# Gather stage: a third row-loaded edge group, and a reordered tail for the last-edge bookkeeping

A Trainium2 kernel in raw Bass, reviewed for correctness before it was run.

## The reference

~~~python
import numpy as np
import jax
import jax.numpy as jnp
def _softmax(x, axis=-1):
    return jax.nn.softmax(x, axis=axis)
def _gelu(x):
    return jax.nn.gelu(x, approximate=True)
def _silu(x):
    return jax.nn.silu(x)
def _sigmoid(x):
    return jax.nn.sigmoid(x)
def _layernorm(x, axis=-1, eps=1e-05):
    m = jnp.mean(x, axis=axis, keepdims=True)
    v = jnp.var(x, axis=axis, keepdims=True)
    return (x - m) / jnp.sqrt(v + eps)
def _scatter_add(tgt, idx, src, axis=0):
    return tgt.at[idx].add(src)
def _segment_sum(src, seg, n):
    return jax.ops.segment_sum(src, seg, n)
kernel_name = 'mk_gps_d2_gnn_r16_5f9f5f'
def setup_inputs(seed: int=0):
    np.random.seed(seed)
    _w = jnp.asarray
    def _rec_inputs():
        import jax
        import jax.numpy as jnp
        _gk = jax.random.key(seed)
        x = -0.0003713 + 1 * jax.random.normal(jax.random.fold_in(_gk, 1), (6250, 256), jnp.float32)
        src = jax.random.randint(jax.random.fold_in(_gk, 2), (100000,), 0, 6250, jnp.int32)
        dst = jnp.minimum((6250 * jax.random.uniform(jax.random.fold_in(_gk, 3), (100000,)) ** 2.0).astype(jnp.int32), 99999)
        _o = jnp.argsort(dst, stable=True)
        src = src[_o]
        dst = dst[_o]
        return (x, src, dst)
    x, src, dst = _rec_inputs()
    def _L0_gnn_setup():
        import jax, jax.numpy as jnp
        import numpy as np
        N_NODES = 3125
        key = jax.random.key(seed)
        k1, k2, k3 = jax.random.split(key, 3)
        x = jax.random.normal(k1, (N_NODES, 256), dtype=jnp.float32)
        W = jax.random.normal(k2, (256, 256), dtype=jnp.float32) * (1.0 / np.sqrt(256))
        edge_index = jax.random.randint(k3, (2, 100000), 0, N_NODES, dtype=jnp.int64)
        return {'x': x, 'W': W, 'edge_index': edge_index}
    _L0_gnn_all = _L0_gnn_setup()
    _L0_gnn_in = {k: v for k, v in _L0_gnn_all.items() if k in ('W',)}
    del _L0_gnn_all
    def _L0_mix_setup():
        import jax, jax.numpy as jnp
        import numpy as np
        HEADS = 4
        DIM_HEAD = 32
        key = jax.random.key(seed)
        k1, k2, k3 = jax.random.split(key, 3)
        B, L, D = (16, 512, 256)
        hidden = HEADS * DIM_HEAD
        x = jax.random.normal(k1, (B, L, D), dtype=jnp.float32)
        W_qkv = jax.random.normal(k2, (D, 3 * hidden), dtype=jnp.float32) * D ** (-0.5)
        W_out = jax.random.normal(k3, (hidden, D), dtype=jnp.float32) * hidden ** (-0.5)
        b_out = jnp.zeros((D,), dtype=jnp.float32)
        return {'x': x, 'W_qkv': W_qkv, 'W_out': W_out, 'b_out': b_out}
    _L0_mix_all = _L0_mix_setup()
    _L0_mix_in = {k: v for k, v in _L0_mix_all.items() if k in ('W_qkv', 'W_out', 'b_out')}
    del _L0_mix_all
    def _L0_ffn_setup():
        import jax, jax.numpy as jnp
        import numpy as np
        B, S, H, F, E, K = (8, 256, 256, 512, 16, 2)
        EPS = 1e-05
        key = jax.random.key(seed)
        ks = jax.random.split(key, 9)
        sc = 0.02
        return {'x': jax.random.normal(ks[0], (B, S, H), dtype=jnp.float32), 'gate_w': jax.random.normal(ks[1], (H, E), dtype=jnp.float32) * sc, 'gate_b': jnp.zeros((E,), dtype=jnp.float32), 'w1': jax.random.normal(ks[2], (E, H, F), dtype=jnp.float32) * sc, 'b1': jnp.zeros((E, F), dtype=jnp.float32), 'w2': jax.random.normal(ks[3], (E, F, H), dtype=jnp.float32) * sc, 'b2': jnp.zeros((E, H), dtype=jnp.float32), 'gamma': jnp.ones((H,), dtype=jnp.float32), 'beta': jnp.zeros((H,), dtype=jnp.float32)}
    _L0_ffn_all = _L0_ffn_setup()
    _L0_ffn_in = {k: v for k, v in _L0_ffn_all.items() if k in ('gate_w', 'gate_b', 'w1', 'b1', 'w2', 'b2', 'gamma', 'beta')}
    del _L0_ffn_all
    def _L1_gnn_setup():
        import jax, jax.numpy as jnp
        import numpy as np
        N_NODES = 6250
        N_EDGES = 200000
        IN_FEATS = 256
        OUT_FEATS = 256
        key = jax.random.key(seed)
        k1, k2, k3, k4 = jax.random.split(key, 4)
        x = jax.random.normal(k1, (N_NODES, IN_FEATS), dtype=jnp.float32)
        edge_index = jax.random.randint(k2, (2, N_EDGES), 0, N_NODES, dtype=jnp.int64)
        bound = 1.0 / np.sqrt(2 * IN_FEATS)
        W = jax.random.uniform(k3, (OUT_FEATS, 2 * IN_FEATS), minval=-bound, maxval=bound, dtype=jnp.float32)
        b = jax.random.uniform(k4, (OUT_FEATS,), minval=-bound, maxval=bound, dtype=jnp.float32)
        return {'x': x, 'edge_index': edge_index, 'W': W, 'b': b}
    _L1_gnn_all = _L1_gnn_setup()
    _L1_gnn_in = {k: v for k, v in _L1_gnn_all.items() if k in ('W', 'b')}
    del _L1_gnn_all
    def _L1_mix_setup():
        import jax, jax.numpy as jnp
        import numpy as np
        D_MODEL = 256
        NHEAD = 8
        D_HEAD = D_MODEL // NHEAD
        DIM_FF = 1024
        B, L = (4, 1024)
        LN_EPS = 1e-05
        def _layernorm(x, g, b):
            mu = jnp.mean(x, axis=-1, keepdims=True)
            var = jnp.mean((x - mu) ** 2, axis=-1, keepdims=True)
            return (x - mu) * jax.lax.rsqrt(var + LN_EPS) * g + b
        def _phi(x):
            return jnp.where(x > 0, x + 1.0, jnp.exp(x))
        key = jax.random.key(seed)
        ks = jax.random.split(key, 16)
        s_in = 1.0 / np.sqrt(D_MODEL)
        s_ff = 1.0 / np.sqrt(DIM_FF)
        inp = {'x': jax.random.normal(ks[0], (B, L, D_MODEL), dtype=jnp.float32), 'Wq': jax.random.normal(ks[1], (D_MODEL, D_MODEL), dtype=jnp.float32) * s_in, 'bq': jnp.zeros((D_MODEL,), jnp.float32), 'Wk': jax.random.normal(ks[2], (D_MODEL, D_MODEL), dtype=jnp.float32) * s_in, 'bk': jnp.zeros((D_MODEL,), jnp.float32), 'Wv': jax.random.normal(ks[3], (D_MODEL, D_MODEL), dtype=jnp.float32) * s_in, 'bv': jnp.zeros((D_MODEL,), jnp.float32), 'Wo': jax.random.normal(ks[4], (D_MODEL, D_MODEL), dtype=jnp.float32) * s_in, 'bo': jnp.zeros((D_MODEL,), jnp.float32), 'W1': jax.random.normal(ks[5], (D_MODEL, DIM_FF), dtype=jnp.float32) * s_in, 'b1': jnp.zeros((DIM_FF,), jnp.float32), 'W2': jax.random.normal(ks[6], (DIM_FF, D_MODEL), dtype=jnp.float32) * s_ff, 'b2': jnp.zeros((D_MODEL,), jnp.float32), 'ln1_g': jnp.ones((D_MODEL,), jnp.float32), 'ln1_b': jnp.zeros((D_MODEL,), jnp.float32), 'ln2_g': jnp.ones((D_MODEL,), jnp.float32), 'ln2_b': jnp.zeros((D_MODEL,), jnp.float32)}
        return inp
    _L1_mix_all = _L1_mix_setup()
    _L1_mix_in = {k: v for k, v in _L1_mix_all.items() if k in ('Wq', 'bq', 'Wk', 'bk', 'Wv', 'bv', 'Wo', 'bo', 'W1', 'b1', 'W2', 'b2', 'ln1_g', 'ln1_b', 'ln2_g', 'ln2_b')}
    del _L1_mix_all
    def _L1_ffn_setup():
        import jax, jax.numpy as jnp
        import numpy as np
        B, S, D = (8, 256, 256)
        H = 4 * D
        CAPACITY = 0.5
        key = jax.random.key(seed)
        ks = jax.random.split(key, 6)
        x = jax.random.normal(ks[0], (B, S, D), dtype=jnp.float32)
        attention_mask = jnp.zeros((B, 1, 1, S), dtype=jnp.float32)
        wr = jax.random.normal(ks[1], (D, 1), dtype=jnp.float32) * 0.02
        br = jnp.zeros((1,), dtype=jnp.float32)
        w1 = jax.random.normal(ks[2], (D, H), dtype=jnp.float32) * 0.02
        b1 = jnp.zeros((H,), dtype=jnp.float32)
        w2 = jax.random.normal(ks[3], (H, D), dtype=jnp.float32) * 0.02
        b2 = jnp.zeros((D,), dtype=jnp.float32)
        return {'x': x, 'attention_mask': attention_mask, 'wr': wr, 'br': br, 'w1': w1, 'b1': b1, 'w2': w2, 'b2': b2}
    _L1_ffn_all = _L1_ffn_setup()
    _L1_ffn_in = {k: v for k, v in _L1_ffn_all.items() if k in ('attention_mask', 'wr', 'br', 'w1', 'b1', 'w2', 'b2')}
    del _L1_ffn_all
    return {'x': x, 'src': src, 'dst': dst, 'L0_gnn_W': _L0_gnn_in['W'], 'L0_mix_W_qkv': _L0_mix_in['W_qkv'], 'L0_mix_W_out': _L0_mix_in['W_out'], 'L0_mix_b_out': _L0_mix_in['b_out'], 'L0_ffn_gate_w': _L0_ffn_in['gate_w'], 'L0_ffn_gate_b': _L0_ffn_in['gate_b'], 'L0_ffn_w1': _L0_ffn_in['w1'], 'L0_ffn_b1': _L0_ffn_in['b1'], 'L0_ffn_w2': _L0_ffn_in['w2'], 'L0_ffn_b2': _L0_ffn_in['b2'], 'L0_ffn_gamma': _L0_ffn_in['gamma'], 'L0_ffn_beta': _L0_ffn_in['beta'], 'L1_gnn_W': _L1_gnn_in['W'], 'L1_gnn_b': _L1_gnn_in['b'], 'L1_mix_Wq': _L1_mix_in['Wq'], 'L1_mix_bq': _L1_mix_in['bq'], 'L1_mix_Wk': _L1_mix_in['Wk'], 'L1_mix_bk': _L1_mix_in['bk'], 'L1_mix_Wv': _L1_mix_in['Wv'], 'L1_mix_bv': _L1_mix_in['bv'], 'L1_mix_Wo': _L1_mix_in['Wo'], 'L1_mix_bo': _L1_mix_in['bo'], 'L1_mix_W1': _L1_mix_in['W1'], 'L1_mix_b1': _L1_mix_in['b1'], 'L1_mix_W2': _L1_mix_in['W2'], 'L1_mix_b2': _L1_mix_in['b2'], 'L1_mix_ln1_g': _L1_mix_in['ln1_g'], 'L1_mix_ln1_b': _L1_mix_in['ln1_b'], 'L1_mix_ln2_g': _L1_mix_in['ln2_g'], 'L1_mix_ln2_b': _L1_mix_in['ln2_b'], 'L1_ffn_attention_mask': _L1_ffn_in['attention_mask'], 'L1_ffn_wr': _L1_ffn_in['wr'], 'L1_ffn_br': _L1_ffn_in['br'], 'L1_ffn_w1': _L1_ffn_in['w1'], 'L1_ffn_b1': _L1_ffn_in['b1'], 'L1_ffn_w2': _L1_ffn_in['w2'], 'L1_ffn_b2': _L1_ffn_in['b2']}
def reference(x, src, dst, L0_gnn_W, L0_mix_W_qkv, L0_mix_W_out, L0_mix_b_out, L0_ffn_gate_w, L0_ffn_gate_b, L0_ffn_w1, L0_ffn_b1, L0_ffn_w2, L0_ffn_b2, L0_ffn_gamma, L0_ffn_beta, L1_gnn_W, L1_gnn_b, L1_mix_Wq, L1_mix_bq, L1_mix_Wk, L1_mix_bk, L1_mix_Wv, L1_mix_bv, L1_mix_Wo, L1_mix_bo, L1_mix_W1, L1_mix_b1, L1_mix_W2, L1_mix_b2, L1_mix_ln1_g, L1_mix_ln1_b, L1_mix_ln2_g, L1_mix_ln2_b, L1_ffn_attention_mask, L1_ffn_wr, L1_ffn_br, L1_ffn_w1, L1_ffn_b1, L1_ffn_w2, L1_ffn_b2):
    import jax
    import jax.numpy as jnp
    def _L0_gnn_ref(x, W, edge_index):
        import jax, jax.numpy as jnp
        import numpy as np
        N_NODES = 3125
        N = x.shape[0]
        src, dst = (edge_index[0], edge_index[1])
        h = x @ W
        deg = jax.ops.segment_sum(jnp.ones_like(dst, dtype=h.dtype), dst, num_segments=N)
        deg_inv_sqrt = jnp.where(deg > 0, jax.lax.rsqrt(jnp.maximum(deg, 1)), 0.0)
        norm = deg_inv_sqrt[src] * deg_inv_sqrt[dst]
        msgs = h[src] * norm[:, None]
        out = jax.ops.segment_sum(msgs, dst, num_segments=N)
        return out
    def _L0_mix_ref(x, W_qkv, W_out, b_out):
        import jax, jax.numpy as jnp
        import numpy as np
        HEADS = 4
        DIM_HEAD = 32
        B, L, D = x.shape
        scale = DIM_HEAD ** (-0.5)
        qkv = jnp.einsum('bld,df->blf', x, W_qkv)
        qkv = qkv.reshape(B, L, 3, HEADS, DIM_HEAD)
        q = jnp.transpose(qkv[:, :, 0], (0, 2, 1, 3)) * scale
        k = jax.nn.softmax(jnp.transpose(qkv[:, :, 1], (0, 2, 1, 3)), axis=2)
        v = jnp.transpose(qkv[:, :, 2], (0, 2, 1, 3))
        context = jnp.einsum('bhld,bhle->bhde', k, v)
        out = jnp.einsum('bhde,bhld->bhle', context, q)
        out = jnp.transpose(out, (0, 2, 1, 3)).reshape(B, L, HEADS * DIM_HEAD)
        return jnp.einsum('blf,fd->bld', out, W_out) + b_out
    def _L0_ffn_ref(x, gate_w, gate_b, w1, b1, w2, b2, gamma, beta):
        import jax, jax.numpy as jnp
        import numpy as np
        B, S, H, F, E, K = (8, 256, 256, 512, 16, 2)
        EPS = 1e-05
        gate_logits = x @ gate_w + gate_b
        topk_vals, topk_idx = jax.lax.top_k(gate_logits, K)
        topk_w = jax.nn.softmax(topk_vals, axis=-1)
        h = jax.nn.relu(jnp.einsum('bsh,ehf->bsef', x, w1) + b1)
        expert_out = jnp.einsum('bsef,efh->bseh', h, w2) + b2
        sel = jnp.take_along_axis(expert_out, topk_idx[:, :, :, None], axis=2)
        moe = jnp.sum(topk_w[..., None] * sel, axis=2)
        y = x + moe
        mu = jnp.mean(y, axis=-1, keepdims=True)
        var = jnp.var(y, axis=-1, keepdims=True)
        return (y - mu) / jnp.sqrt(var + EPS) * gamma + beta
    def _L1_gnn_ref(x, edge_index, W, b):
        import jax, jax.numpy as jnp
        import numpy as np
        N_NODES = 6250
        N_EDGES = 200000
        IN_FEATS = 256
        OUT_FEATS = 256
        dst, src = (edge_index[0], edge_index[1])
        agg = jnp.zeros_like(x).at[dst].set(x[src])
        h = jnp.concatenate((x, agg), axis=-1)
        return h @ W.T + b
    def _L1_mix_ref(x, Wq, bq, Wk, bk, Wv, bv, Wo, bo, W1, b1, W2, b2, ln1_g, ln1_b, ln2_g, ln2_b):
        import jax, jax.numpy as jnp
        import numpy as np
        D_MODEL = 256
        NHEAD = 8
        D_HEAD = D_MODEL // NHEAD
        DIM_FF = 1024
        B, L = (4, 1024)
        LN_EPS = 1e-05
        def _layernorm(x, g, b):
            mu = jnp.mean(x, axis=-1, keepdims=True)
            var = jnp.mean((x - mu) ** 2, axis=-1, keepdims=True)
            return (x - mu) * jax.lax.rsqrt(var + LN_EPS) * g + b
        def _phi(x):
            return jnp.where(x > 0, x + 1.0, jnp.exp(x))
        Bq, Lq, _ = x.shape
        q = (x @ Wq + bq).reshape(Bq, Lq, NHEAD, D_HEAD)
        k = (x @ Wk + bk).reshape(Bq, Lq, NHEAD, D_HEAD)
        v = (x @ Wv + bv).reshape(Bq, Lq, NHEAD, D_HEAD)
        q_phi = _phi(q)
        k_phi = _phi(k)
        kv = jnp.einsum('blhd,blhe->bhde', k_phi, v)
        k_sum = k_phi.sum(axis=1)
        z = 1.0 / (jnp.einsum('blhd,bhd->blh', q_phi, k_sum) + 1e-06)
        out = jnp.einsum('blhd,bhde,blh->blhe', q_phi, kv, z)
        out = out.reshape(Bq, Lq, D_MODEL) @ Wo + bo
        x = _layernorm(x + out, ln1_g, ln1_b)
        ff = jax.nn.relu(x @ W1 + b1) @ W2 + b2
        x = _layernorm(x + ff, ln2_g, ln2_b)
        return x
    def _L1_ffn_ref(x, attention_mask, wr, br, w1, b1, w2, b2):
        import jax, jax.numpy as jnp
        import numpy as np
        B, S, D = (8, 256, 256)
        H = 4 * D
        CAPACITY = 0.5
        b, s, d = x.shape
        weights = (jnp.einsum('bsd,do->bso', x, wr) + br)[..., 0]
        k = max(1, int(CAPACITY * s))
        kk = k - 1 if k > 1 else 1
        _, idx = jax.lax.top_k(weights, k)
        sel_idx = idx[:, :kk]
        sel = jnp.take_along_axis(x, sel_idx[:, :, None], axis=1)
        h = jax.nn.gelu(jnp.einsum('bkd,dh->bkh', sel, w1) + b1)
        y = jnp.einsum('bkh,hd->bkd', h, w2) + b2
        w_sel = jnp.take_along_axis(weights, sel_idx, axis=1)
        y = y * w_sel[..., None]
        batch_idx = jnp.arange(b)[:, None]
        processed = jnp.zeros_like(x).at[batch_idx, sel_idx].set(y)
        return processed + x
    edge_index = jnp.stack([src, dst])
    xn = _layernorm(x, axis=-1)
    x = x + _L0_gnn_ref(xn, L0_gnn_W, edge_index) + _L0_mix_ref(xn[None], L0_mix_W_qkv, L0_mix_W_out, L0_mix_b_out)[0]
    x = x + _L0_ffn_ref(_layernorm(x, axis=-1)[None], L0_ffn_gate_w, L0_ffn_gate_b, L0_ffn_w1, L0_ffn_b1, L0_ffn_w2, L0_ffn_b2, L0_ffn_gamma, L0_ffn_beta)[0]
    xn = _layernorm(x, axis=-1)
    x = x + _L1_gnn_ref(xn, edge_index, L1_gnn_W, L1_gnn_b) + _L1_mix_ref(xn[None], L1_mix_Wq, L1_mix_bq, L1_mix_Wk, L1_mix_bk, L1_mix_Wv, L1_mix_bv, L1_mix_Wo, L1_mix_bo, L1_mix_W1, L1_mix_b1, L1_mix_W2, L1_mix_b2, L1_mix_ln1_g, L1_mix_ln1_b, L1_mix_ln2_g, L1_mix_ln2_b)[0]
    x = x + _L1_ffn_ref(_layernorm(x, axis=-1)[None], L1_ffn_attention_mask, L1_ffn_wr, L1_ffn_br, L1_ffn_w1, L1_ffn_b1, L1_ffn_w2, L1_ffn_b2)[0]
    return x
_drawn_inputs = setup_inputs
def setup_inputs(seed=0):
    import zlib
    import numpy as np
    out = dict(_drawn_inputs(seed))
    spreads = {'L0_mix_b_out': (0.0, 0.1),
     'L0_ffn_gate_b': (0.0, 0.1),
     'L0_ffn_b1': (0.0, 0.718),
     'L0_ffn_b2': (0.0, 0.1),
     'L0_ffn_gamma': (1.0, 0.2),
     'L0_ffn_beta': (0.0, 0.1),
     'L1_mix_bq': (0.0, 0.8),
     'L1_mix_bk': (0.0, 0.8),
     'L1_mix_bv': (0.0, 0.1),
     'L1_mix_bo': (0.0, 0.1),
     'L1_mix_b1': (0.0, 0.417),
     'L1_mix_b2': (0.0, 0.298),
     'L1_mix_ln1_g': (1.0, 0.2),
     'L1_mix_ln1_b': (0.0, 0.1),
     'L1_mix_ln2_g': (1.0, 0.2),
     'L1_mix_ln2_b': (0.0, 0.1),
     'L1_ffn_b1': (0.0, 0.8),
     'L1_ffn_b2': (0.0, 0.8)}
    factors = {'L1_gnn_b': 7.074,
     'L1_mix_Wq': 8.0,
     'L1_mix_Wk': 8.0,
     'L1_ffn_wr': 7.537,
     'L1_ffn_w1': 8.0,
     'L1_ffn_w2': 8.0}
    for name, (base, spread) in spreads.items():
        noise = np.random.default_rng([zlib.crc32(name.encode()), seed]).standard_normal(out[name].shape)
        drawn = base * np.exp(spread * noise) if base else spread * noise
        out[name] = jnp.asarray(drawn.astype(out[name].dtype))
    for name, factor in factors.items():
        out[name] = (out[name] * factor).astype(out[name].dtype)
    return out
~~~

## The kernel before

This version passed the check below.

Parts that the change does not touch are left out, as marked.

~~~python
from contextlib import ExitStack
import concourse.bass as bass
from concourse import mybir
ALU = mybir.AluOpType
ACT = mybir.ActivationFunctionType
AX_X = mybir.AxisListType.X
F32 = mybir.dt.float32
F32R = mybir.dt.float32r
BF16 = mybir.dt.bfloat16
I32 = mybir.dt.int32
U32 = mybir.dt.uint32
RMAX = bass.bass_isa.ReduceOp.max
ds = bass.ds
P = 128
D = 256
KB = D // P
N_NODES = 6250
T = -(-N_NODES // P)
ROWS = T * P
LAST = N_NODES - (T - 1) * P
N_EDGES = 100000
GE = 4
ET = 784
G = ET // GE
EDGES = ET * P
NO_EDGE = EDGES
KVW = 257
E = 16
F0 = 512
FB0 = F0 // P
MAX_TILES = 2 * ROWS // P + E
F1 = 1024
FB1 = F1 // P
HEAD = 32
KEEP = N_NODES // 2 - 1
KT = -(-KEEP // P)
SCALE0 = HEAD ** -0.5
BITS = 4
ROUNDS = 32 // BITS
DIGITS = 2 ** BITS - 1
FMAX = 3.4028234e38
# ... lines 42 to 77 left out
def staggered(eng, parts, n=T, of=2):
    far = max(lag for lag, _ in parts)
    def turn(i):
        for lag, step in parts:
# ... lines 82 to 102 left out
class Scope:
    def __init__(self, nc, ctx, tag):
        self.nc, self.ctx, self.tag = nc, ctx, tag
    def sb(self, name, shape, dt=F32):
        return self.ctx.enter_context(self.nc.sbuf_tensor(f"{self.tag}_{name}", shape, dt))
    def bank(self, name, *shape):
        whole = self.ctx.enter_context(self.nc.psum_tensor(f"{self.tag}_{name}", [P, 512], F32))
# ... lines 110 to 116 left out
    def sem(self, name):
        return self.nc.alloc_semaphore(f"{self.tag}_{name}")
# ... lines 119 to 165 left out
class Kernel:
    def __init__(self, nc, io):
        self.nc, self.io = nc, io
        self.out = io["out"]
        dram = lambda name, shape, dt=F32: nc.dram_tensor(name, shape, dt).ap()
# ... lines 171 to 178 left out
    def build(self, stages=99):
        nc = self.nc
        with ExitStack() as ctx:
# ... lines 182 to 196 left out
            self.valid = s.sb("valid", [P, T])
            self.last_edge = s.sb("last_edge", [P, T])
            self.agg_row = s.sb("agg_row", [P, T], I32)
            self.top_w = s.sb("top_w", [P, T, 2])
# ... lines 201 to 254 left out
    def front_stage(self):
        nc, io = self.nc, self.io
        X, XT = self.X, self.XT
        HE = 16
        AHEAD = 13
        NX = T - AHEAD
        NH = 4
        NS = 4
        PAIRS = T // 2
        NE = 14
        S = NX - 2 * NE
        LATE = NE - NH
        early = list(range(LATE, NE)) + list(range(LATE))
        XC = 7
        GP = G // 2
        LOW = P // 2
        HIGH = ROWS // LOW
        assert ET == HE * T and NX % 2 == 0 and T % 2 == 1
        with ExitStack() as ctx:
# ... lines 274 to 315 left out
            with nc.Block() as block:
                @block.sync
                def _(sp):
# ... lines 319 to 347 left out
                    for i in range(NE // 2):
                        store_early(2 * i)
                        store_early(2 * i + 1)
                        if i < AHEAD // 2:
                            store(NE + i)
                    for i in range(NE + AHEAD // 2, PAIRS + 1):
                        store(i)
                    sp.wait_ge(raw_out, 16 * NE)
                    for b in range(NS):
                        sp.wait_ge(hs_out[b], 16 * ((PAIRS + 1 - NE - b + NS - 1) // NS))
                    sp.wait_ge(zeroed, 16 * n)
                    sp.wait_ge(reach_in, 32)
# ... lines 360 to 385 left out
                def _(act):
# ... lines 387 to 428 left out
                    copy_xt(T - 1, 0)
                    for i in range(NE + AHEAD // 2 + 1, PAIRS):
                        scale(i)
                    scale(PAIRS, 1)
                @block.vector
                def _(dve):
# ... lines 435 to 487 left out
                    dve.wait_ge(deg_done, 1)
                    nc.vector.tensor_scalar(deg1[:, :], deg[:, :], 1.0, None, ALU.max).then_inc(deg_chain, 1)
                    nc.vector.tensor_scalar(has[:, :], deg[:, :], 0.0, None, ALU.is_gt).then_inc(deg_chain, 1)
                    dve.wait_ge(inv_ready, 1)
# ... lines 492 to 506 left out
                    by_group = dst_rows[:, :].rearrange("p (c e) -> p c e", c=2)
                    for k, op in enumerate((ALU.min, ALU.max)):
                        nc.vector.tensor_reduce(reach[:, k, :], by_group, AX_X, op).then_inc(reach_ready, 1)
                    dve.wait_ge(src_in, 16)
                    link(nc.vector.tensor_scalar(part[:, :], self.srcI[:, :], 127, None, ALU.bitwise_and))
# ... lines 512 to 544 left out
                            last = nc.tensor.matmul(h_ps[i % NH][:, t % 2, :], XT[:, c, t * P:(t + 1) * P], self.W0[:, c, 0:D],
                                                    start=(c == 0), stop=(c == KB - 1))
                        if t % 2 or t == T - 1:
                            last.then_inc(h_done, 1)
                    def beside(i, p, h):
                        count_in(AHEAD + i, (AHEAD + p) % 2)
                        if not isinstance(i, int) or i >= 2:
                            turn(i - 2, p)
                    paired(pe, lambda t, p, h: count_in(t, p), AHEAD)
                    pe.wait_ge(consts_in, 16 * 6)
                    for i in range(4):
                        beside(i, i % 2, i // 2)
                    with pe.Fori(2, S // 2) as h:
                        for p in range(2):
                            beside(2 * h + p, p, h)
                    pe.wait_ge(w_in, 16)
                    for i in range(S, NX):
                        beside(i, i % 2, i // 2)
                        project(i - S)
                    for k in range(2):
                        turn(NX - 2 + k, k)
                    pe.wait_ge(halves_ready, 1)
                    pe.wait_ge(spread_ready, 2)
                    nc.tensor.matmul(deg[:, :], spread_low[:, LOW:3 * LOW], halves[:, 0, :], start=True, stop=False)
                    nc.tensor.matmul(deg[:, :], spread_low[:, 0:2 * LOW], halves[:, 1, :], start=False, stop=True).then_inc(deg_done, 1)
                    project(2 * NE)
                    project(2 * NE + 1)
                    for i in range(AHEAD // 2):
                        for k in range(2):
                            turn(NX + 2 * i + k, k)
                        for k in range(2):
                            project(2 * (NE + i + 1) + k)
                    turn(T - 1, 0)
                    for t in range(2 * (NE + AHEAD // 2 + 1), T):
                        project(t)
    def gather_stage(self):
        nc, io = self.nc, self.io
        X = self.X
        NB = 8
        NM = 4
        NH = 8
        BY_ROW = (192, 193)
        ROWED = slice(GE * BY_ROW[0], GE * BY_ROW[-1] + GE)
        KR = GE * len(BY_ROW)
        NA = 4
        NS = 4
        NP = 2
        LAG = 4
        PT = 2 * GE
        PAIRS = G // 2
        with ExitStack() as ctx:
            s = self.scope(ctx, "gcn")
            msg = [self.XN[:, i * GE * D:(i + 1) * GE * D].rearrange("p (c d) -> p c d", d=D) for i in range(NM)]
            rowed = self.XN[:, NM * GE * D:NM * GE * D + KR * D]
            hot = [s.sb(f"hot{i}", [P, GE, P]) for i in range(NH // 2)]
            lo_hot = [s.sb(f"lo_hot{i}", [P, P, PT], BF16) for i in range(NS // 2)]
            hi_eq = [s.sb(f"hi_eq{i}", [P, T, PT], BF16) for i in range(2)]
            hi_hot = [s.sb(f"hi_hot{i}", [P, T, PT], BF16) for i in range(NS // 2)]
            seen_sb = [s.sb(f"seen_sb{i}", [P, PT * T], I32) for i in range(2)]
            tile_no = [s.sb(f"tile_no{i}", [P, PT * T]) for i in range(2)]
            last_seen = s.sb("last_seen", [P, PT * T])
            last_tile = s.sb("last_tile", [P, PT * T])
            bits = lo_hot[0][:, :, :].rearrange("p n c -> p (n c)").bitcast(I32)[:, 0:PT * T]
            steps = s.sb("steps", [P, 2])
            fixed = NM * GE * D + KR * D
            rest = self.XN[:, fixed:]
            two_of = lambda i: rest[:, 2 * G * i:2 * G * (i + 1)].rearrange("p (k g) -> p k g", k=2)
            one_of = lambda i: rest[:, G * i:G * (i + 1)]
            scale, tile_f, mask, reach_f = [two_of(i) for i in range(4)]
            taken = 2 * G
            for i in range(NH // 2):
                hot.append(rest[:, taken:taken + GE * P].rearrange("p (c n) -> p c n", n=P))
                taken += GE * P
            for i in range(NS // 2):
                lo_hot.append(rest[:, taken:taken + P * PT // 2].bitcast(BF16).rearrange("p (n c) -> p n c", c=PT))
                taken += P * PT // 2
                hi_hot.append(rest[:, taken:taken + T * PT // 2].bitcast(BF16).rearrange("p (n c) -> p n c", c=PT))
                taken += T * PT // 2
            keys = rest[:, taken:taken + P]
            values = rest[:, taken + P:taken + 2 * P + 1]
            qc = rest[:, taken:taken + D]
            xt = [piece.rearrange("p (b n) -> p b n", b=KB) for piece in (rest[:, taken + 2 * P + 1:taken + 2 * P + 1 + D], s.sb("xt1", [P, D])[:, :])]
            taken += 2 * P + 1 + D
# ... lines 628 to 630 left out
            CW = 512
            NC = -(-N_NODES // CW)
            SLOTS = (0, 1, 2, 4, 5, 6)
            NK = len(SLOTS)
            KQ = (T - 1) // NK
            CHUNKED = 2
            ATT = CHUNKED + KQ
            PLAIN = ATT + KQ
# ... lines 639 to 663 left out
            acc = s.banks("acc", NA, D)
            seen = s.banks("seen", NP, PT * T)
            tab_bank = s.bank("tab")
            tab = tab_bank[:, 0:2 * G].rearrange("p (k g) -> p k g", k=2)
# ... lines 668 to 726 left out
            with nc.Block() as block:
# ... lines 728 to 743 left out
                def _(act):
# ... lines 745 to 789 left out
                    with act.Fori(ATT, PLAIN) as q:
                        for k in range(NS):
                            for b in (2 * k, 2 * k + 1):
# ... lines 793 to 797 left out
                                if b % 2 == 0:
                                    pair(q, k)
                    with act.Fori(PLAIN, PAIRS // NS) as q:
                        for k in range(NS):
                            pair(q, k)
                    for h in range(PAIRS // NS * NS, PAIRS + 1):
                        if h < PAIRS:
                            place(h, h % NS)
                        keep_seen(h - 1, (h - 1) % NS)
                        if h < PAIRS:
                            next_tiles(h - 2, (h - 2) % NS)
                @block.gpsimd
                def _(pool):
                    for g in range(G):
                        if g in BY_ROW:
                            continue
                        b = g % NB
# ... lines 815 to 828 left out
                def _(dve):
# ... lines 830 to 834 left out
                    nc.vector.memset(values[:, P:P + 1], 1.0).then_inc(ones_ready, 1)
                    nc.vector.memset(steps[:, 0:1], float(PT)).then_inc(step_ready, 1)
                    nc.vector.memset(steps[:, 1:2], 2.0 * PT).then_inc(step_ready, 1)
                    nc.vector.memset(last_seen[:, :], 0.0)
                    nc.vector.memset(last_tile[:, :], 0.0)
                    nc.vector.memset(zero_row[:, :], 0.0)
# ... lines 841 to 872 left out
                    cols = [None]
                    def columns(g, b, q):
                        cols[0] = dve.value_load(column[0:1, ds(g, 1)], min_val=0, max_val=(T - 2) * D)
                    def sources(g, b, q):
# ... lines 877 to 879 left out
                        after(dve, seen_ready, h - NS + 1)
                        nc.vector.tensor_tensor(lo_hot[k % NS][:, :, :], self.src_lo[:, ds(PT * h, PT)].unsqueeze(1).broadcast_to([P, P, PT]),
                                                self.iota_8[:, :, :], ALU.is_equal).then_inc(src_hot, 1)
                        after(dve, hi_ready, h - 1)
                        nc.vector.tensor_tensor(hi_eq[k % 2][:, :, :], self.src_hi[:, ds(PT * h, PT)].unsqueeze(1).broadcast_to([P, T, PT]),
                                                self.iota_8[:, 0:T, :], ALU.is_equal).then_inc(src_hot, 1)
                    def targets(g, b, q):
                        after(dve, summed, g - NH + 1)
                        nc.vector.tensor_tensor(hot[b % NH][:, :, :], self.dst_lo[:, ds(GE * g, GE)].unsqueeze(2).broadcast_to([P, GE, P]),
                                                self.iota[:, :].unsqueeze(1).broadcast_to([P, GE, P]), ALU.is_equal).then_inc(hot_ready, 1)
                    def add_up(g, b, q, seen_so_far=0):
                        after(dve, summed, g + 1)
                        after(dve, added, 2 * g)
                        after(dve, attended, seen_so_far)
                        for k in range(2):
                            x = X[:, ds(cols[0] + k * D, D)]
                            nc.vector.scalar_tensor_tensor(x, acc[b % NA][:, :], scale[:, k, ds(g, 1)], x, ALU.mult, ALU.add).then_inc(added, 1)
                    def last_edges(g, b, q):
                        if b % 2 == 1:
                            return
                        h, k = NB // 2 * q + b // 2, b // 2
                        after(dve, seen_copied, h + 1)
                        after_alone(dve, self.passed, lasts_kept, 2 * h)
                        nc.vector.copy_predicated(last_seen[:, :], seen_sb[k % 2][:, :], seen[k % NP][:, :]).then_inc(lasts_kept, 1)
                        after_alone(dve, self.passed, tile_no_ready, h)
                        nc.vector.copy_predicated(last_tile[:, :], seen_sb[k % 2][:, :], tile_no[k % 2][:, :]).then_inc(lasts_kept, 1)
                    def chunk(c):
                        dve.wait_ge(chunk_done, c + 1)
                        nc.vector.tensor_reduce(chunk_max[:, c:c + 1], sides[c % 2][:, 0:min(CW, N_NODES - c * CW)], AX_X, ALU.max).then_inc(chunk_taken, 1)
                    def add_attention(t, p, n, m):
                        after(dve, add_done, n)
# ... lines 911 to 913 left out
                    def turn(q, b, done=0):
                        late = (NB * q + b - LAG, (b - LAG) % NB, q + (b - LAG) // NB)
                        have = not isinstance(q, int) or late[0] >= 0
                        ahead = not isinstance(q, int) or NB * q + b < G
                        if have:
                            columns(*late)
                        if ahead:
                            sources(NB * q + b, b, q)
                            targets(NB * q + b, b, q)
                        if have:
                            add_up(*late, done)
                            last_edges(*late)
                    for g in range(CHUNKED * NB):
                        turn(g // NB, g % NB)
                        if 2 <= g < NC + 2:
                            chunk(g - 2)
                        if g == NC + 2:
                            dve.wait_ge(chunk_taken, NC)
                            nc.vector.tensor_reduce(key_max[:, :], chunk_max[:, :], AX_X, ALU.max).then_inc(max_ready, 1)
                    dve.wait_ge(max_turned, 1)
                    nc.vector.tensor_scalar(less_max[:, :], side[0:1, 0:P], -1.0, None, ALU.mult).then_inc(max_ready, 1)
                    with dve.Fori(CHUNKED, ATT) as q:
                        for b in range(NB):
                            turn(q, b)
                    dve.wait_ge(ctx_ready, 1)
                    nc.vector.tensor_copy(k_sum[:, :], ctx_ps[:, P:P + 1]).then_inc(ctx_chain, 1)
                    dve.wait_ge(ctx_chain, 1)
                    nc.vector.reciprocal(k_inv[:, :], k_sum[:, :]).then_inc(ctx_chain, 1)
                    dve.wait_ge(ctx_chain, 2)
                    nc.vector.tensor_scalar(keys[:, :], ctx_ps[:, 0:P], k_inv[:, 0:1], SCALE0, ALU.mult, ALU.mult).then_inc(ctx_chain, 1)
                    dve.wait_ge(ctx_chain, 3)
                    nc.vector.tensor_tensor(values[:, 0:P], keys[:, :], self.same_head[:, :], ALU.mult).then_inc(ctx_chain, 1)
                    dve.wait_ge(qc_done, 1)
                    nc.vector.tensor_copy(qc[:, :], side[:, 0:D]).then_inc(ctx_chain, 1)
                    dve.wait_ge(m_done, 1)
                    nc.vector.tensor_copy(self.M[:, :, :], side[:, :].rearrange("p (b d) -> p b d", d=D)).then_inc(ctx_chain, 1)
                    dve.sem_inc(attended, 1)
                    with dve.Fori(ATT, PLAIN) as q:
                        for b in range(NB):
                            t = NK * (q - ATT) + sum(x < b for x in SLOTS)
                            turn(q, b, t + 1)
                            if b in SLOTS:
                                add_attention(t, SLOTS.index(b) % 2, t + 2, 2 * (NB * q + b - LAG + 1))
                    add_attention(T - 1, 0, T + 1, 2 * (NB * PLAIN - LAG))
                    dve.wait_ge(attended, T + 1)
                    with dve.Fori(PLAIN, G // NB) as q:
                        for b in range(NB):
                            turn(q, b)
                    n_groups = wide_count(dve)
                    for g in range(G // NB * NB, G + LAG):
                        turn(g // NB, g % NB)
                    dve.wait_ge(lasts_kept, 2 * PAIRS)
                    link(nc.vector.tensor_scalar(bits[:, :], last_seen[:, :].bitcast(I32), 23, None, ALU.logical_shift_right))
                    link(nc.vector.scalar_tensor_tensor(last_seen[:, :], last_tile[:, :], 256.0, bits[:, :], ALU.mult, ALU.add))
                    link(nc.vector.tensor_reduce(self.last_edge[:, :], last_seen[:, :].rearrange("p (c t) -> p t c", c=PT), AX_X, ALU.max))
                    dve.wait_ge(added, 2 * G)
                    def add_wide(g, first, end, off, no):
                        with dve.Fori(first, end) as j:
                            after(dve, wide_summed, j + off + 1)
                            nc.vector.tensor_scalar(iota_j[:, :], self.iota[:, :], tile_base[:, ds(j, 1)], None, ALU.add).then_inc(wide_base, 1)
                            after(dve, wide_base, j + off + 1)
                            nc.vector.tensor_tensor(hot[0][:, :, :], self.dstF[:, ds(GE * g, GE)].unsqueeze(2).broadcast_to([P, GE, P]),
                                                    iota_j[:, :].unsqueeze(1).broadcast_to([P, GE, P]), ALU.is_equal).then_inc(wide_hot, 1)
                            after(dve, wide_summed, j + off + 2)
                            nc.vector.scalar_tensor_tensor(X[:, ds(j * D, D)], acc[0][:, :], self.dinv[:, ds(j, 1)], X[:, ds(j * D, D)],
                                                           ALU.mult, ALU.add).then_inc(wide_added, 1)
                            after(dve, wide_added, j + off + 1)
                    for ready in (wide_base, wide_hot, wide_added):
                        dve.sem_inc(ready, T)
                    wide_groups(dve, add_wide, n_groups)
                @block.tensor
                def _(pe):
                    pe.sem_inc(wide_summed, T + 1)
                    nc.tensor.transpose(tab[0:T, 0, 0:P], self.dinv[:, :], self.ident[:, :]).then_inc(turned, 1)
                    pe.wait_ge(dinv_t_ready, 1)
                    nc.tensor.matmul(tab[:, :, :], dinv_t[:, :], of_tile[:, :, :], start=True, stop=True).then_inc(tab_done, 1)
                    def sum_up(g, b, q):
                        n = edge_tiles(g)
                        by_row = isinstance(g, int) and g in BY_ROW
                        if by_row:
                            pe.wait_ge(rowed_in, 16 * P * KR)
                        else:
                            after(pe, msg_in[b], 16 * GE * q + 16 * n)
                        i = BY_ROW.index(g) if by_row else 0
                        m = rowed[:, GE * D * i:GE * D * (i + 1)].rearrange("p (c d) -> p c d", d=D) if by_row else msg[b % NM]
                        after(pe, hot_ready, g + 1)
                        after(pe, added, 2 * (g - NA + 1))
                        for c in range(n):
                            last = nc.tensor.matmul(acc[b % NA][:, :], hot[b % NH][:, c, :], m[:, c, :], start=(c == 0), stop=(c == n - 1))
                        last.then_inc(summed, 1)
                    def see(h, k):
                        after(pe, hi_ready, h + 1)
                        after(pe, lasts_kept, 2 * (h - NP + 1))
                        for c in range(PT):
                            last = nc.tensor.matmul(seen[k % NP][:, c * T:(c + 1) * T], lo_hot[k % NS][:, :, c], hi_hot[k % NS][:, :, c], start=True, stop=True)
                        last.then_inc(seen_ready, 1)
                    def groups(q, n):
                        for b in range(n):
                            sum_up(NB * q + b, b, q)
                            if b % 2 == 1:
                                see(NB // 2 * q + b // 2, b // 2)
                    def key_chunk(c):
                        w = min(CW, N_NODES - c * CW)
# ... lines 1017 to 1035 left out
                    for g in range(CHUNKED * NB):
                        b, q = g % NB, g // NB
                        sum_up(g, b, q)
                        if b % 2 == 1:
                            see(g // 2, b // 2)
                        if g < NC:
                            key_chunk(g)
                    pe.wait_ge(max_ready, 1)
                    nc.tensor.matmul(side[0:1, 0:P], key_max[:, :], self.ident[:, :], start=True, stop=True).then_inc(max_turned, 1)
                    pe.wait_ge(max_ready, 2)
                    keys_and_values(1, 1, LAST)
                    context(1, LAST)
                    with pe.Fori(CHUNKED, ATT) as q:
                        for b in range(NB):
                            n = NK * (q - CHUNKED) + sum(x < b for x in SLOTS) + 2
                            if b in SLOTS:
                                keys_and_values(n, SLOTS.index(b) % 2, P)
                            sum_up(NB * q + b, b, q)
                            if b % 2 == 1:
                                see(NB // 2 * q + b // 2, b // 2)
                            if b in SLOTS:
                                context(n, P)
                    nc.tensor.matmul(ctx_ps[:, :], self.M[0:1, 0, 0:P], self.M[0:1, 0, 0:P + 1], start=False, stop=True).then_inc(ctx_ready, 1)
                    pe.wait_ge(w_in, 32)
                    pe.wait_ge(ctx_chain, 4)
                    nc.tensor.matmul(side[:, 0:D], values[:, 0:P], wq_t, start=True, stop=True).then_inc(qc_done, 1)
                    pe.wait_ge(ctx_chain, 5)
                    for b in range(KB):
                        last = nc.tensor.matmul(side[:, b * D:(b + 1) * D], qc[:, b * P:(b + 1) * P], w_out, start=True, stop=True)
                    last.then_inc(m_done, 1)
                    pe.wait_ge(ctx_chain, 6)
                    pe.wait_ge(b_in, 16)
                    pe.sem_inc(add_done, 1)
                    attention(1, 0)
                    with pe.Fori(ATT, PLAIN) as q:
                        for b in range(NB):
                            sum_up(NB * q + b, b, q)
                            if b % 2 == 1:
                                see(NB // 2 * q + b // 2, b // 2)
                            if b in SLOTS:
                                j = SLOTS.index(b)
                                attention(NK * (q - ATT) + j + 2, (j + 1) % 2)
                    with pe.Fori(PLAIN, G // NB) as q:
                        groups(q, NB)
                    n_groups = wide_count(pe)
                    groups(G // NB, G % NB)
                    def sum_wide(g, first, end, off, no):
                        after_alone(pe, self.passed, wide_in, 16 * GE * (no + 1))
                        with pe.Fori(first, end) as j:
                            after(pe, wide_hot, j + off + 1)
                            for c in range(GE):
                                last = nc.tensor.matmul(acc[0][:, :], hot[0][:, c, :], msg[0][:, c, :], start=(c == 0), stop=(c == GE - 1))
                            last.then_inc(wide_summed, 1)
                    pe.wait_ge(added, 2 * G)
                    wide_groups(pe, sum_wide, n_groups)
    def moe_stage(self):
        nc = self.nc
        with ExitStack() as ctx:
            s = self.scope(ctx, "moe")
            half = KB * F0 + FB0 * D
            places = [self.held[0][:, half * i:half * (i + 1)] for i in range(2)]
            self.w1 = [w[:, 0:KB * F0].rearrange("p (b n) -> p b n", b=KB) for w in places]
            self.w2 = [w[:, KB * F0:half].rearrange("p (f d) -> p f d", d=D) for w in places]
            self.b2 = [s.sb(f"b2{i}", [P, D]) for i in range(2)]
            self.b1 = s.sb("b1", [P, E * FB0])
            self.beta = s.sb("beta", [P, D])
            self.rank_of = s.sb("rank_of", [P, 2 * T])
            self.start_of = s.sb("start_of", [P, 2 * T])
            self.gap_e = s.sb("gap_e", [P, T])
            self.listed = s.sb("listed", [P, MAX_TILES + 2], I32)
            self.gate()
            nc.clear_and_free_semaphores(nc.allocated_since(self.early_sems))
            nc.all_engine_barrier()
            self.experts(s)
    def weights(self, eng, e, p):
        io = self.io
        eng.dma_start(self.w1[p][:, :, :], io["e_w1"][ds(e, 1)].rearrange("o (b p) n -> p (o b) n", p=P)).then_inc(self.w_in[p], 16)
        eng.dma_start(self.w2[p][:, :, :], io["e_w2"][ds(e, 1)].rearrange("o (b p) n -> p (o b) n", p=P)).then_inc(self.w_in[p], 16)
        eng.dma_start(self.b2[p][:, :], spread(io["e_b2"][ds(e, 1), :], P)).then_inc(self.w_in[p], 16)
    def busy(self, bank, count):
        ones = self.ones[:, :].bitcast(BF16)
        for _ in range(count):
            self.nc.tensor.matmul(bank[:, :].rearrange("p (k n) -> p k n", k=2), ones[:, 0:P], ones.unsqueeze(1).broadcast_to([P, 2, 2 * P]), start=True, stop=True)
    def gate(self):
        nc, io = self.nc, self.io
        X = self.X
        XN = self.XN
        CT = 7
        C = T // CT
        PC = 2 * CT
        HB = 4
        marks, tile_words = C * PC * P // 2, PC * MAX_TILES
        assert C * CT == T and marks + (HB - 1) * tile_words <= KB * ROWS and PC % 2 == 0
        with ExitStack() as ctx:
# ... lines 1130 to 1187 left out
            CH = 14
            PL = 7
# ... lines 1190 to 1193 left out
            with nc.Block() as block:
# ... lines 1195 to 1236 left out
                def _(dve):
# ... lines 1238 to 1267 left out
                    def best(c, k):
                        if 0 <= c < C:
                            dve.wait_ge(chosen, CH * c + 1 + 6 * k)
                            nc.vector.tensor_reduce(top_v[:, k, tiles_in(c)], (less if k else logits)[:, :, :], AX_X, ALU.max).then_inc(chosen, 1)
                    def equal(c, k):
                        if 0 <= c < C:
# ... lines 1274 to 1279 left out
                    def first(c, k):
                        if 0 <= c < C:
                            dve.wait_ge(chosen, CH * c + 4 + 6 * k)
                            nc.vector.tensor_reduce(number[:, :], marked[:, :, :], AX_X, ALU.max).then_inc(chosen, 1)
                    def choose(c, k):
                        if 0 <= c < C:
# ... lines 1286 to 1295 left out
                    def carry(c):
                        if 0 <= c < C:
                            dve.wait_ge(chosen, CH * c + 13)
                            with nc.allow_low_precision(reason="whole numbers up to T"):
                                nc.vector.tensor_reduce(taken[:, c + 1, CT, :], taken[:, c, :, :].rearrange("p t e -> p e t"), AX_X, ALU.add).then_inc(chosen, 1)
                    def own(c):
                        if 0 <= c < C:
# ... lines 1303 to 1305 left out
                    def rank(c):
                        if 0 <= c < C:
                            dve.wait_ge(placed, PL * c + 1)
                            nc.vector.tensor_reduce(self.rank_of[:, PC * c:PC * c + PC], own_rank[:, :, :, :].rearrange("p k t e -> p (k t) e"), AX_X, ALU.add).then_inc(placed, 1)
                    def to_whole(c):
                        if 0 <= c < C:
# ... lines 1312 to 1400 left out
                    rank(c)
                    link(nc.vector.tensor_scalar(tiles[:, :], tiles_i[:, :], 1.0, None, ALU.max), 2)
                    to_whole(c)
                    link(nc.vector.tensor_tensor_scan(tile_end[:, :], tiles[:, :], zero[:, :], 0.0, ALU.add, ALU.add), 3)
# ... lines 1405 to 1410 left out
                    link(nc.vector.tensor_tensor(start_each, pick[:, :, :, :, :].rearrange("p c k t e -> p (c k t) e"),
                                                 start_b[:, :].unsqueeze(1).broadcast_to([P, 2 * T, E]), ALU.mult), 6)
                    link(nc.vector.tensor_reduce(self.start_of[:, :], start_each, AX_X, ALU.add))
                    dve.wait_ge(placed, PL * C)
                    link(nc.vector.tensor_tensor(tile_of[:, :, :].rearrange("p c i -> p (c i)"), self.start_of[:, :], window[:, :, :].rearrange("p c i -> p (c i)"), ALU.add))
# ... lines 1416 to 1432 left out
                    dve.wait_ge(high_used, C)
                    nc.vector.tensor_scalar(token_base, list_ps[:, 0, :], 1.0, 1.0, ALU.max, ALU.subtract)
                    link(nc.vector.tensor_scalar(token_tile, list_ps[:, 0, :], 1.0, None, ALU.max))
                    link(nc.vector.reciprocal(inverse, token_tile))
                    link(nc.vector.scalar_tensor_tensor(token_place, list_ps[:, 1, :], 0.25, inverse, ALU.add, ALU.mult))
# ... lines 1438 to 1487 left out
    def experts(self, s):
        nc, io = self.nc, self.io
        w1, w2, b2, b1, beta, w_in = self.w1, self.w2, self.b2, self.b1, self.beta, self.w_in
        RING = 4
        if True:
# ... lines 1493 to 1531 left out
            with nc.Block() as block:
# ... lines 1533 to 1630 left out
                def _(dve):
# ... lines 1632 to 1640 left out
                    def turn(i):
                        after(dve, turned_ready, i + 1)
                        nc.vector.tensor_copy(xst[:, :, :], turned[:, :, :]).then_inc(xst_ready, 1)
                    link(nc.vector.tensor_copy(last_i[:, :], self.last_edge[:, :]))
                    link(nc.vector.tensor_scalar(edge_tile[:, :], last_i[:, :], 8, 7, ALU.logical_shift_right, ALU.logical_shift_left))
                    link(nc.vector.tensor_scalar(edge_at[:, :], last_i[:, :], 255, 1, ALU.bitwise_and, ALU.logical_shift_right))
                    link(nc.vector.tensor_tensor(edge_f[:, :], edge_tile[:, :], edge_at[:, :], ALU.add))
                    link(nc.vector.tensor_scalar(no_edge[:, :], self.last_edge[:, :], 0.0, float(NO_EDGE), ALU.is_equal, ALU.mult))
                    link(nc.vector.tensor_tensor(edge_f2[:, :], edge_f[:, :], no_edge[:, :], ALU.add))
                    link(nc.vector.tensor_copy(edge[:, :], edge_f2[:, :]))
# ... lines 1651 to 1718 left out
    def combine_stage(self):
        nc, io = self.nc, self.io
        X, XT = self.X, self.XT
        XN = self.XN
# ... lines 1723 to 1974 left out
    def attend_stage(self):
        nc, io = self.nc, self.io
        X, XT = self.X, self.XT
        XN = self.XN
        KW = P + P // HEAD
        HB = P // HEAD
# ... lines 1981 to 2212 left out
    def select_stage(self):
        nc, io = self.nc, self.io
        with ExitStack() as ctx:
# ... lines 2216 to 2231 left out
            TS = 7
# ... lines 2233 to 2251 left out
            TP = T + T % 2
# ... lines 2253 to 2261 left out
            NB = 4
            XC = 10
            assert TP % XC == 0
            LISTED = 2 + 3 + 3 + 1 + 3 + (ROUNDS - 1) * (1 + 3 + 1) + 1 + 2 + 2 + 13
# ... lines 2266 to 2282 left out
            with nc.Block() as block:
# ... lines 2284 to 2334 left out
                def _(dve):
# ... lines 2336 to 2347 left out
                    def largest_digit(r, values):
# ... lines 2349 to 2352 left out
                        dve.wait_ge(counted, r + 1)
                        link(nc.vector.tensor_reduce(part[:, :], total[:, 0:DIGITS * TS].rearrange("p (d t) -> p d t", t=TS), AX_X, ALU.add))
                        link(nc.vector.scalar_tensor_tensor(enough[:, :], part[:, :], float(KEEP), self.digit_f[:, r, :], ALU.is_ge, ALU.mult))
                        link(nc.vector.tensor_reduce(digit[:, :], enough[:, :], AX_X, ALU.max))
                    as_float(trial[:, :], self.digit_i[:, 0, :], sign[:, :], flip[:, :])
                    largest_digit(0, trial[:, :])
# ... lines 2359 to 2527 left out
def kernel(**inputs):
# ... lines 2529 to 2533 left out
    for name, v in arrays.items():
        io[name] = nc.dram_tensor(f"in_{name}", v.shape, mybir.dt.from_np(v.dtype), kind="ExternalInput").ap()
    io["out"] = nc.dram_tensor("out", (ROWS, D), F32, kind="ExternalOutput").ap()
# ... lines 2537 to 2540 left out
~~~

## The change

The gather stage fetches source rows for 196 groups of edges, mostly through indirect DMAs issued by GpSimd. Groups listed in `BY_ROW` are instead loaded row by row into their own part of `XN`. The change adds group 191 to that list, so that GpSimd has one group fewer to issue. It also moves the last `see` matmuls ahead of the last sums, so that the vector engine can finish `last_edge` while TensorE is still adding up the final four groups.

~~~diff
--- before.py
+++ after.py
@@ -582,9 +582,9 @@
         X = self.X
         NB = 8
         NM = 4
         NH = 8
-        BY_ROW = (192, 193)
+        BY_ROW = (191, 192, 193)
         ROWED = slice(GE * BY_ROW[0], GE * BY_ROW[-1] + GE)
         KR = GE * len(BY_ROW)
         NA = 4
         NS = 4
@@ -959,14 +959,19 @@
                     with dve.Fori(PLAIN, G // NB) as q:
                         for b in range(NB):
                             turn(q, b)
                     n_groups = wide_count(dve)
-                    for g in range(G // NB * NB, G + LAG):
+                    for g in range(G // NB * NB, G):
                         turn(g // NB, g % NB)
+                    for g in range(G - LAG, G):
+                        last_edges(g, g % NB, g // NB)
                     dve.wait_ge(lasts_kept, 2 * PAIRS)
                     link(nc.vector.tensor_scalar(bits[:, :], last_seen[:, :].bitcast(I32), 23, None, ALU.logical_shift_right))
                     link(nc.vector.scalar_tensor_tensor(last_seen[:, :], last_tile[:, :], 256.0, bits[:, :], ALU.mult, ALU.add))
-                    link(nc.vector.tensor_reduce(self.last_edge[:, :], last_seen[:, :].rearrange("p (c t) -> p t c", c=PT), AX_X, ALU.max))
+                    nc.vector.tensor_reduce(self.last_edge[:, :], last_seen[:, :].rearrange("p (c t) -> p t c", c=PT), AX_X, ALU.max)
+                    for g in range(G - LAG, G):
+                        columns(g, g % NB, g // NB)
+                        add_up(g, g % NB, g // NB)
                     dve.wait_ge(added, 2 * G)
                     def add_wide(g, first, end, off, no):
                         with dve.Fori(first, end) as j:
                             after(dve, wide_summed, j + off + 1)
@@ -1077,9 +1082,12 @@
                                 attention(NK * (q - ATT) + j + 2, (j + 1) % 2)
                     with pe.Fori(PLAIN, G // NB) as q:
                         groups(q, NB)
                     n_groups = wide_count(pe)
-                    groups(G // NB, G % NB)
+                    for h in range(G // NB * NB // 2, PAIRS):
+                        see(h, h % NS)
+                    for g in range(G // NB * NB, G):
+                        sum_up(g, g % NB, g // NB)
                     def sum_wide(g, first, end, off, no):
                         after_alone(pe, self.passed, wide_in, 16 * GE * (no + 1))
                         with pe.Fori(first, end) as j:
                             after(pe, wide_hot, j + off + 1)
~~~

## The check

The check is the build for the chip, then a run in the instruction-level simulator with its race detector on. The run must end, and the outputs must be finite and agree with the reference within bounds. The ways it can end:

A. it passes
B. a data race: two accesses to the same memory (SBUF, PSUM or DRAM) that nothing orders, a PSUM bank conflict among them
C. a semaphore race: a wait that different increments can meet, or an increment or clear that is not ordered with a wait and can change what the wait sees
D. deadlock or hang: instructions wait on each other for ever, whether the build finds the cycle, the simulator stops, or the run times out
E. NaN or inf turns up in an output or on the way
F. wrong values: finite, but they differ from the reference by more than the check allows
G. a read of memory that was never written or still holds another tile's data, or an access out of bounds
H. the build refuses the kernel: no space, an operand or instruction that the hardware rules do not allow, or a check of the builder such as low-precision accumulation
I. the chip stops the program with an error

## The review, before the run

Numbers used: G = 784 / 4 = 196, PAIRS = 98, NB = 8, LAG = 4, NA = 4, T = 49. KQ = 48 // 6 = 8, so ATT = 10, PLAIN = 18 and G // NB = 24.

**Message buffers and `msg_in` (least trust).** GpSimd runs an unrolled Python loop, and `if g in BY_ROW: continue` now skips 191 as well as 192 and 193. Group 191 is b = 7, q = 23.

On TensorE, `sum_up` picks the row path with `by_row = isinstance(g, int) and g in BY_ROW`. The old members 192 and 193 are summed after the loops with integer g. Group 191 lies inside `with pe.Fori(PLAIN, G // NB) as q: groups(q, NB)`, where q runs 18..23 and g is `NB * q + b`, a loop expression. The vector engine's `not isinstance(q, int)` tests confirm that loop values are not integers. So `by_row` is False for 191 and the ordinary path is emitted.

That path waits `after(pe, msg_in[b], 16 * GE * q + 16 * n)`. At q = 23, with n = 4, it asks for 64 * 23 + 64 = 1536 on `msg_in[7]`. GpSimd now serves b = 7 for g = 7, 15, ..., 183, which is 23 groups of 64, or 1472. Row loads count on `rowed_in`, so nothing supplies the missing 64. TensorE stops there with `summed` at 191.

The others then block. The vector engine's turn for g = 195 calls `add_up(191)`, which needs `summed` 192. `see(95)` follows `sum_up(191)` in program order, so ScalarE's `keep_seen(95)` has no input either. Nothing in the diff peels the last trip or makes the loop choose `rowed`. The old set was safe only because both members were at or above 192.

**Row buffer and space.** KR grows from 8 to 12, so `fixed` = 4096 + 3072 = 7168. The visible `taken` ends at 392 + 2048 + 1416 + 513 = 4369, a total of 11537. `XN` appears to hold 12593 floats per partition, leaving about 1056. Lines 628 to 630 are hidden and could use some of it, so a build refusal is possible but not indicated. `rowed_in` is awaited at 16 * 128 * 12 = 24576, scaled with KR on the visible side.

**Reordered `see` on TensorE.** `range(G // NB * NB // 2, PAIRS)` gives h = 96, 97, with k = 0, 1 matching the old b // 2. `see(96)` needs `lasts_kept` 190 and `see(97)` needs 192. These come from `last_edges(188)` and `last_edges(190)` in the vector engine's turns for 192 and 194, neither of which waits for a later sum. No cycle arises here.

**Accumulators.** `sum_up(195)` needs `added` 2 * 192 = 384, which `add_up(191)` provides in the turn for 195. The four `acc` banks cover groups 192..195 until the delayed `add_up` calls. Safe on its own.

**Vector tail.** Turns 192..195 handle late groups 188..191. `last_edges(192)` and `last_edges(194)` then give h = 96 and 97, and the odd b return. `lasts_kept` still totals 196. `columns(g, ...)` is reloaded before each delayed `add_up`, so `cols[0]` is right.

**`bits` over `lo_hot[0]`.** It is written after `lasts_kept` reaches 196, which through `seen_copied` and `seen_ready` follows the last `see`. `sum_up` does not read `lo_hot`. Safe.

**Dropped `link` on `last_edge`.** The next visible reader is the expert stage, after this block ends and after an all-engine barrier in `moe_stage`. Safe by the visible code.

**Numerics.** The order of additions into X is unchanged, and the `last_edge` arithmetic is unchanged.

If the loop's wait did not block, `msg[3]` would still hold group 187 and the result would be wrong values. The wait is there, so the stall comes first.

Chances: A 4%, B 2%, C 2%, D 83%, E 0%, F 2%, G 1%, H 6%, I 0%.

Forecast: D.

## The result

The version deadlocked.

~~~text
DeadlockException: Deadlock detected!
simulate(): machine quiescent with 5 timeline(s) still parked — deadlock:
  core 0 I-24136: parked on SemWait { wait: SyncWait { sync_type: semaphore, id: 182, ant_name: Some("gcn_seen_ready"), wait_mode: sem_ge_imm, wait_value: Some(96), wait_reg: None }, receive_overhead_ns: 4 }
  core 0 I-26647: parked on SemWait { wait: SyncWait { sync_type: semaphore, id: 180, ant_name: Some("gcn_summed"), wait_mode: sem_ge_imm, wait_value: Some(192), wait_reg: None }, receive_overhead_ns: 8 }
  core 0 I-28986: parked on SemWait { wait: SyncWait { sync_type: semaphore, id: 183, ant_name: Some("gcn_seen_copied"), wait_mode: sem_ge_imm, wait_value: Some(96), wait_reg: None }, receive_overhead_ns: 11 }
  core 0 I-30083: parked on SemWait { wait: SyncWait { sync_type: semaphore, id: 176, ant_name: Some("gcn_msg_in7"), wait_mode: sem_ge_reg, wait_value: None, wait_reg: Some("PE_tmp_29948") }, receive_overhead_ns: 12 }
  core 0 I-30277: parked on SemWait { wait: SyncWait { sync_type: semaphore, id: 97, ant_name: Some("barrier_Pool_Activation_PE_DVE_SP_release"), wait_mode: sem_ge_imm, wait_value: Some(1), wait_reg: None }, receive_overhead_ns: 0 }
  The program has branches, so an instruction said to be still to come may never run.
  Core 0: PE is stuck at I-30083 (RegisterAlu, just before kernel.py:1007): gcn_msg_in7 (Sem176) is 1472 and must be >= 1536. Everything found on this core that adds to it has run; PL I-26540 (DMACopy, kernel.py:817) is the last in program order.
  Core 0: ACT is stuck at I-24136 (EventSemaphore, just before kernel.py:755): gcn_seen_ready (Sem182) is 95 and must be >= 96. PE I-29995 (Matmult, kernel.py:1013) adds 1 on each pass of its loop, and PE is stuck in that loop at I-30083; 5 more instructions would add to it.
  Core 0: PL is stuck at I-26647 (RegisterMove, just before kernel.py:817): gcn_summed (Sem180) is 191 and must be >= 192. PE I-29964 (Matmult, kernel.py:1007) adds 1 on each pass of its loop, and PE is stuck in that loop at I-30083; 11 more instructions would add to it.
  Core 0: SP is stuck at I-30277 (EventSemaphore, just before kernel.py:1205): barrier_Pool_Activation_PE_DVE_SP_release (Sem97) is 0 and must be >= 1. PL I-30280 (EventSemaphore) would add 4, but comes 49 instructions after I-26647, where PL is stuck; 6 more instructions would add to it.
[cut]
~~~

## The repair

A later version passed the same check. Against the failing version:

~~~diff
--- before.py
+++ after.py
@@ -577,19 +577,19 @@
                     turn(T - 1, 0)
                     for t in range(2 * (NE + AHEAD // 2 + 1), T):
                         project(t)
     def gather_stage(self):
         nc, io = self.nc, self.io
         X = self.X
         NB = 8
         NM = 4
         NH = 8
-        BY_ROW = (191, 192, 193)
+        BY_ROW = (192, 193)
         ROWED = slice(GE * BY_ROW[0], GE * BY_ROW[-1] + GE)
         KR = GE * len(BY_ROW)
         NA = 4
         NS = 4
         NP = 2
         LAG = 4
         PT = 2 * GE
         PAIRS = G // 2
         with ExitStack() as ctx:
~~~

## Why

**The fault.** Adding 191 to `BY_ROW` changed what GpSimd does for that group but not how TensorE waits for it, and the two choices disagree.

On GpSimd the group loop is plain Python, so `if g in BY_ROW: continue` drops group 191 (b = 7). For b = 7 it now serves groups 7, 15, ..., 183. That is 23 groups of 64 increments, so `msg_in[7]` ends at 1472.

On TensorE group 191 lies inside `with pe.Fori(PLAIN, G // NB) as q: groups(q, NB)`, at q = 23, b = 7. There g is the loop expression `NB * q + b`. The test `by_row = isinstance(g, int) and g in BY_ROW` is therefore False whatever `BY_ROW` holds. The ordinary branch is built, and its wait comes to 64 * 23 + 64 = 1536.

**How the message comes about.** PE is parked on `gcn_msg_in7` in mode `sem_ge_reg`, which fits a target computed in the loop. The tool says it "is 1472 and must be >= 1536" and that everything found that adds to it has run. At the root there is no cycle but a missing supplier.

The other engines stop behind PE:

- **ACT.** PE's order in that trip is `sum_up` of 190, `sum_up` of 191, then `see(95)`. PE stops at the second, so `seen_ready` stays at 95 and ACT waits for 96.
- **DVE.** The remaining parked entry, I-28986, waits for `gcn_seen_copied` 96. In `last_edges` that is h + 1 with h = 95, so late group 190, in the turn for 194. The copy of `see(95)`'s result, which is ACT's part, never comes.
- **GpSimd.** It waits for `summed` 192 with 191 reached. Groups 191 and 195 share `msg[3]`, so this fits the load of group 195 waiting for the sum of 191. The wait itself is among the lines left out. It would not help PE to let this load go: group 195 is awaited on `msg_in[3]`.
- **SP.** It waits for a barrier release that GpSimd would give later.

**The repair.** It restores `BY_ROW = (192, 193)` and changes nothing else. GpSimd issues group 191 again, a 24th group for b = 7, and 24 * 64 = 1536 meets the wait. Both remaining members are summed after the loop with integer g, so both engines agree again. `ROWED`, `KR` and `fixed` follow from the tuple.

This removes the fault and does not merely silence the check, but it gives up the third row-loaded group. The rule that a member must be summed with an integer g, which groups 16 to 191 are not, is still unstated in the code.

The moved `see` calls, the delayed `columns` and `add_up`, and the dropped `link` on `last_edge` are still there in the passing version. They have nothing to do with the deadlock.

To keep 191 by row, the smallest step the code suggests is to end the last PE loop at `G // NB - 1` and call `groups(G // NB - 1, NB)` in Python, so that g is an integer. Not run.

**Not settled.** The runs do not show whether PE's use of the row load works with three groups: PE never reached the wait for 16 * 128 * 12 = 24576 on `rowed_in`. Since the simulation began, the build did not refuse the larger row buffer. Whether other users of `BY_ROW` exist among the lines left out is not shown.

## On a chip

Yes. The wait is part of TensorE's program and the missing 64 increments come from no DMA the code issues, so a chip would hang in the same place. This rests on the code's counts and on the Trainium skill's "Debugging Trainium Hangs", which names semaphore waits that cannot be satisfied as a kernel-level cause of hangs.

## The review in hindsight

The review was right, and the tool shows its numbers: 1472 against 1536 on `msg_in[7]`, with `summed` at 191. The deciding step was to ask what kind of value g is where 191 is summed: "Group 191 lies inside `with pe.Fori(PLAIN, G // NB) as q: groups(q, NB)`". From there `isinstance(g, int)` is False, and GpSimd's skip has no counterpart on TensorE.

One detail downstream was off. The review wrote "The vector engine's turn for g = 195 calls `add_up(191)`, which needs `summed` 192." The vector engine stops one turn earlier. In the turn for 194, `last_edges` of group 190 has h = 95 and runs `after(dve, seen_copied, h + 1)`, which needs the `see(95)` that the review itself found blocked. Following that result through `seen_copied` would have shown it. The letter and the cause do not depend on this.

## What to carry to other kernels

When a set of special cases grows, find for each engine whether the new member falls in an unrolled Python range or in a hardware loop. A test such as `isinstance(g, int) and g in SET` silently takes the ordinary branch for every trip of a hardware loop in which g is a loop expression and not an integer.

Whenever a producer skips an item, recount that semaphore's total against the last wait on it, slot by slot. Here one count for b = 7, 23 * 64 against 24 * 64, shows the hang before any run.
